# A change to a kernel

A Trainium2 kernel in raw Bass for eight cores. Each change is traced through the code before it is run; then its result is given, and at the end why.

## The inputs

From the reference program:

~~~python
kernel_name = 'mk_metaformer_d1_conv_nchw384_898b98'
~~~

The reference program's inputs, by name, type and shape, before any split over the cores:

~~~text
x: float32 [4, 384, 64, 64]
L0_conv_ln_w: float32 [96]
L0_conv_ln_b: float32 [96]
L0_conv_w_qkv: float32 [128, 96]
L0_conv_bn1_g: float32 [128]
L0_conv_bn1_b: float32 [128]
L0_conv_bn1_m: float32 [128]
L0_conv_bn1_v: float32 [128]
L0_conv_w_proj: float32 [384, 384]
L0_conv_bn2_g: float32 [384]
L0_conv_bn2_b: float32 [384]
L0_conv_bn2_m: float32 [384]
L0_conv_bn2_v: float32 [384]
L0_ffn_c_fc_1: float32 [1536, 32]
L0_ffn_c_fc_2: float32 [1, 12]
L0_ffn_c_proj_1: float32 [32, 1536]
L0_ffn_c_proj_2: float32 [12, 1]
~~~

## The kernel

This version passes the check below. Parts that the changes do not touch are left out, as marked.

~~~python
from contextlib import ExitStack
from itertools import chain
import numpy as np
import concourse.bass as bass
from concourse import mybir
F32, F16, BF16 = mybir.dt.float32, mybir.dt.float16, mybir.dt.bfloat16
ALU = mybir.AluOpType
ACT = mybir.ActivationFunctionType
AX = mybir.AxisListType
ds = bass.ds
B, C, H, W = 4, 384, 64, 64
N = H * W
# ... lines 13 to 15 left out
P = 128
PD, QK = 96, 16
QKV = 2 * QK + PD
KT = C // P
CH = 512
NCH = N // CH
NG = OWN // CH
TPC = CH // P
SKIP = C - PD
NT = N // P
DFF, DR, DB = 1536, 32, 12
JT = DFF // P
# ... lines 28 to 31 left out
KPU = 2
NU = NT // KPU
# ... lines 34 to 41 left out
SCALE = QK ** -0.5
EXP_SHIFT = 10 / SCALE
FULL = (6, 12, 14)
POOL_LOW = tuple(i for i in range(NU) if i not in FULL)
NMX = TPC * NCH
HALF = NU // 2
SEGS = 2 * NG
# ... lines 49 to 60 left out
FINISH_STEPS = 4
SKIP_RELU_AT, SKIP_HIGH_AT = ((8, 9, 11, 12), (1, 4, 7, 10)), (13, 12)
LOW_SKIP_AT = 13
SHIFT_RESIDUAL_AT = {(3, 1): 0, (3, 5): 1, (3, 11): 2}
# ... lines 65 to 94 stand in the diff
    return 6 + s % 2
SHIFT_COL = 400
def unit_no(g, i):
    return g * NU + i - HALF
def unit_at(n):
    return divmod(n + HALF, NU)
UNITS = NG * NU - HALF
def low_no(gq, i):
    return sum(unit_no(g, j) >= 0 and (g, j) <= (gq, i) for g in range(gq + 1) for j in POOL_LOW)
def slot_before(gq, i):
    g, j = (gq, i - RING) if i >= RING else (gq - 1, i - RING + NU)
    return (g, j) if g >= 0 and unit_no(g, j) >= 0 else None
def max_tiles_at(n):
    s, u = 1 + n // HALF, n % HALF
    tiles = []
    for seg in (s + 1, s + 2):
        if 2 <= seg < SEGS:
# ... lines 112 to 116 left out
            first = sum(quotas[:at]) + (MAX_AHEAD if seg == 2 else 0)
            tiles += [(seg, idx) for idx in range(first, first + quotas[at])]
    return tiles
assert sorted(tile for n in range(UNITS) for tile in max_tiles_at(n)) == [
    (seg, idx) for seg in range(2, SEGS) for idx in range(MAX_AHEAD if seg == 2 else 0, SEG_MAX)]
def max_tile_of(seg, idx):
    t, c = divmod(idx, EARLY_CHUNKS)
# ... lines 124 to 126 left out
assert all(kt // TPC < EARLY_CHUNKS or kt // TPC >= NCH - 2 for i in FULL for kt in (KPU * i, KPU * i + 1))
def build(nc, A):
    ctx = ExitStack()
    with ctx:
        def sb(name, shape, dt=F32):
            return ctx.enter_context(nc.sbuf_tensor(name, shape, dt))
        def sem(name):
            return ctx.enter_context(nc.semaphore(name))
# ... lines 135 to 142 left out
        wp_hi = sb("wp_hi", [P, KT, C], F16)
        wp_lo = sb("wp_lo", [P, KT, C], F16)
        wp_raw = sb("wp_raw", [P, KT, C])
        fc_raw = sb("fc_raw", [P, DFF])
        fc1 = sb("fc1", [3 * DR, DFF], F16)
        p1t = sb("p1t", [P, JT, DR])
        p2_row = sb("p2_row", [P, C])
        sum_parts = sb("sum_parts", [P, DR])
        fold = sb("fold", [P, C])
        gelu_scale = sb("gelu_scale", [P, 1])
        binv_row = sb("binv_row", [P, C])
        p2_parts = binv_row
        shift_row = sb("shift_row", [P, C])
        tops = sb("tops", [P, 4])
        top = sb("top", [P, 8])
        col_scale = sb("col_scale", [P, KT])
# ... lines 159 to 163 left out
        xm_hi = sb("xm_hi", [P, NG * TPC, C], F16)
        xm_lo = sb("xm_lo", [P, NG * TPC, C], F16)
        xtok = sb("xtok", [P, NCH, TPC, C])
        wide = sb("wide", [P, N])
        xch = wide[0:PD, :]
# ... lines 169 to 175 stand in the diff
        p_lo = pool32[:, 6144:8192].bitcast(F16).rearrange("p (r n) -> p r n", r=RING)
        gel = pool32[:, 0:JT * CH].rearrange("p (j n) -> p j n", j=JT)
        spread = pool32[:, JT * CH:JT * CH + TPC * C].rearrange("p (t c) -> p t c", t=TPC)
        early_p = pool32[:, 6144:8192].rearrange("p (r n) -> p r n", r=EARLY_RING)
# ... lines 180 to 203 left out
        ur = sb("ur", [P, TPC, DR])
        uf = sb("uf", [P, 2, TPC, DR])
        us = sb("us", [P, 2, TPC, 3 * DR], F16)
        uc = sb("uc", [3 * DR, 2, CH], F16)
        ztok = sb("ztok", [P, 2, TPC, DR])
# ... lines 209 to 211 left out
        bn2 = sb("bn2", [P, 2, KT])
# ... lines 213 to 216 left out
        raw_f = wp_lo[:, :, :].rearrange("p k c -> p (k c)").bitcast(F32)[:, 0:C]
        diag_bn = wp_hi[:, :, :].rearrange("p k c -> p (k c)").bitcast(F32)[:, 0:C].rearrange("p (k n) -> p k n", k=KT)
        bn_mean = xm_hi[:, (NG - 1) * TPC:NG * TPC, :].rearrange("p t c -> p (t c)").bitcast(F32)[:, 0:C]
# ... lines 220 to 222 left out
        ps = ctx.enter_context(nc.psum_tensor("ps", [P, 8, 512], F32))
        def bank16(b, dt):
            return ps[:, b, :].bitcast(dt)
        def full_values(kt):
            return vq[:, value_slot(kt // TPC), kt % TPC, 2 * QK:QKV + 1]
        def acc_tile(s, t):
            return ps[:, acc_bank(s), t * (PD + 1):(t + 1) * (PD + 1)]
        def acc_values(s):
            return ps[:, acc_bank(s), 0:TPC * (PD + 1)].rearrange("p (t n) -> p t n", t=TPC)
        def shift_bank(s):
            return SECOND_SHIFT_BANK if s == 1 else acc_bank(s)
        def shift_of(s, n):
            return ps[:, shift_bank(s), SHIFT_COL + n * TPC:SHIFT_COL + (n + 1) * TPC]
# ... lines 236 to 249 left out
        wp_ready = sem("wp_ready")
        shift_added = [sem(f"shift_added{q}") for q in range(NG)]
        p2_ready = sem("p2_ready")
# ... lines 253 to 291 left out
        half_kept = sem("half_kept")
        halves_joined = sem("halves_joined")
        rows_ready = sem("rows_ready")
        rows_copied = sem("rows_copied")
# ... lines 296 to 300 left out
        xt_ready = sem("xt_ready")
        xt_copied = sem("xt_copied")
        y_ready = sem("y_ready")
        x1_ready = sem("x1_ready")
# ... lines 305 to 310 left out
        u_split = sem("u_split")
        ut_ready = sem("ut_ready")
        ut_copied = sem("ut_copied")
        h_ready = sem("h_ready")
        g_ready = sem("g_ready")
        z_ready = sem("z_ready")
        z_copied = sem("z_copied")
        down_done = sem("down_done")
        zt_ready = sem("zt_ready")
        zt_copied = sem("zt_copied")
        result_ready = sem("result_ready")
        spread_pool = sem("spread_pool")
        out_dve = sem("out_dve")
        out_pool = sem("out_pool")
        stored = sem("stored")
        xtok_v = A["xtok"].rearrange("(t p) c -> p t c", p=P)
# ... lines 327 to 329 left out
        def _(sp):
            sp.dma_start(raw_qkv[:, :], A["w_qkv"]).then_inc(qkv_loaded, 16)
            sp.dma_start(ln[:, :], A["ln"].partition_broadcast(P)).then_inc(qkv_loaded, 16)
            for t in range(TPC):
                sp.dma_start(xtok[:, 0, t, :], xtok_v[:, t, :]).then_inc(first_arrived[t], 16)
            for j in range(NCH):
                sp.dma_start(xch[:, ds(j * CH, CH)], A["x"][:, ds(j * CH, CH)]).then_inc(x_arrived[j], 16)
                if j >= 1:
                    sp.dma_start(xtok[:, j, :, :], xtok_v[:, j * TPC:(j + 1) * TPC, :]).then_inc(x_arrived[j], 16)
# ... lines 339 to 344 left out
            loads = [
                (bn_mean, A["bn2_m"].partition_broadcast(P)), (shift_row[:, :], A["bn2_b"].partition_broadcast(P)),
                (sum_parts[:, :], A["sum_parts"]), (p2_row[:, :], A["p2_row"].partition_broadcast(P)),
                (fold[:, :], A["c2_row"].partition_broadcast(P)),
                (fc_raw[0:DR, :], A["fc1_t"]), (fc_raw[DR:2 * DR, :], A["fc1_t"]), (fc_raw[2 * DR:3 * DR, :], A["fc1_t"]),
                (p1t[:, 0:JT // 2, :], A["proj1_t"][0:DFF // 2].rearrange("(j p) a -> p j a", p=P)),
                (p1t[:, JT // 2:, :], A["proj1_t"][DFF // 2:].rearrange("(j p) a -> p j a", p=P)),
            ]
            assert (len(scale_loads), len(scale_loads) + len(loads)) == (N_SCALE_LOADS, N_LOADS)
            with nc.allow_non_contiguous_dma(reason="small vectors, once"):
                for dst, src in scale_loads:
# ... lines 356 to 362 stand in the diff
                    sp.wait_ge(out_dve, (q + 1 - RESULTS_POOL) * TPC)
                sp.dma_start(out_v[:, q * TPC:(q + 1) * TPC, :], xtok[:, q, :, :]).then_inc(stored, 16)
            for t in range(TPC):
                sp.wait_ge(out_dve, (NG - 1 - RESULTS_POOL) * TPC + t + 1)
                sp.dma_start(out_v[:, (NG - 1) * TPC + t, :], xtok[:, NG - 1, t, :]).then_inc(stored, 16)
            sp.wait_ge(stored, 16 * (NG - 1 + TPC))
        @block.tensor
        def _(pe):
            mm = pe.matmul
            def set_up_qkv():
                pe.wait_ge(w1_ready, 1)
                pe.transpose(ps[0:PD, SET_UP_BANK, 0:P], w1, ident[:, :])
                mm(ps[0:PD, SET_UP_BANK, P:P + 1], ident[:, 2 * QK:], sc[:, 3:4], start=True, stop=True)
                mm(ps[:, ROW_BANK, 0:P], ones[:, :], diag[:, :], start=True, stop=True).then_inc(set_pe, 1)
            def set_up_scales():
                pe.wait_ge(tau_ready, 1)
                pe.wait_ge(qkv_scaled, NCH - 1)
                for k in range(KT):
                    mm(ps[:, SCALE_BANK, k * P:(k + 1) * P], ones[:, :], diag_bn[:, k, :], start=True, stop=True)
                pe.transpose(ps[0:4, SCALE_BANK, SCALE_COL:SCALE_COL + P], tops[:, :], ident[:, :]).then_inc(set_pe, 1)
            def set_up_tops():
                pe.wait_ge(tops_ready, 1)
                pe.wait_ge(half_kept, 1)
                pe.wait_ge(rows_copied, 3)
                mm(ps[:, TOPS_BANK, 0:4], ones[0:4, :], diag_top, start=True, stop=True).then_inc(set_pe, 1)
            def qkv_products(j):
# ... lines 389 to 391 left out
                for t in range(TPC):
                    last = mm(ps[:, j % 2, t * QKV:(t + 1) * QKV], xch[:, j * CH + t * P:j * CH + (t + 1) * P], w_qkv[:, :],
                              start=True, stop=True)
                last.then_inc(qkv_ready, 1)
            def turn_stacks(j):
# ... lines 397 to 403 left out
                bk = bank16(2, BF16)
                for t in range(TPC):
                    last = pe.transpose(bk[0:NROW, t * P:(t + 1) * P], stk[:, j % 2, t, 0:NROW], ident_b[:, :])
                    if j < NG:
                        last = pe.transpose(bk[0:NSTK, CH + t * P:CH + (t + 1) * P], stk[:, j % 2, t, P:P + NSTK],
                                            ident_b[:, :])
                last.then_inc(stk_turned, 1)
            def max_tile(seg, idx):
# ... lines 412 to 414 left out
                mm(ps[:, MAX_BANKS[n % 2], :], qs[0:NSTK, ds(seg // 2 * CH + t * P, P)], ks[0:NSTK, c * CH:(c + 1) * CH],
                   start=True, stop=True).then_inc(mx_ready, 1)
            def first_max_tile(c, t):
# ... lines 418 to 421 left out
                mm(ps[:, MAX_BANKS[n % 2], :], qs[0:NSTK, t * P:(t + 1) * P], ks[0:NSTK, ds(c * CH, CH)],
                   start=True, stop=True).then_inc(mx_ready, 1)
            def max_rows(seg):
# ... lines 425 to 427 left out
                elif seg >= 2:
                    pe.wait_ge(half_kept, seg // 2)
# ... lines 430 to 432 left out
            def early_scores(kt):
                pe.wait_ge(rows_copied, 1)
                if kt >= 2:
                    pe.wait_ge(early_exp, kt - 1)
                mm(ps[:, EARLY_BANKS[kt % 2], :], ks[0:NROW, kt * P:(kt + 1) * P], qb[0:NROW, :],
                   start=True, stop=True).then_inc(early_scored, 1)
            def early_values(kt):
# ... lines 440 to 442 left out
                for t in range(TPC):
                    last = mm(acc_tile(0, t), early_p[:, kt % EARLY_RING, t * P:(t + 1) * P], full_values(kt),
                              start=(kt == 0 and t == 0), stop=(kt == EARLY_TILES - 1), skip_group_check=True)
                last.then_inc(early_summed, 1)
            def scores(n):
                g, i = unit_at(n)
                pe.wait_ge(rows_copied, 2 + n // HALF)
# ... lines 450 to 453 left out
                elif n == 1:
                    pe.wait_ge(early_exp, EARLY_TILES)
                for h in range(KPU):
                    kt = KPU * i + h
                    last = mm(ps[:, 2 * (i % 2) + h, :], ks[0:NROW, kt * P:(kt + 1) * P], qs[0:NROW, ds(g * CH, CH)],
                              start=True, stop=True)
                last.then_inc(st_ready, 1)
            def values(n, between):
# ... lines 462 to 467 left out
                if n % HALF == 0:
                    if s == 1:
                        pe.wait_ge(early_exp, EARLY_TILES)
                    elif s % 2 == 0:
                        pe.wait_ge(half_kept, g)
# ... lines 473 to 478 stand in the diff
                    kt = KPU * i + h
                    for t in range(TPC):
                        acc = acc_tile(s, t)
                        at = h * CH + t * P
                        first, final = n % HALF == 0 and h == 0 and t == 0, n % HALF == HALF - 1 and h == KPU - 1
                        if i in FULL:
                            last = mm(acc, p32[:, i % RING, at:at + P], full_values(kt),
                                      start=first, stop=final, skip_group_check=True)
                        else:
                            mm(acc, p_hi[:, i % RING, at:at + P], vs[:, kt, 0:PD + 1],
                               start=first, stop=False, skip_group_check=True)
                            mm(acc[:, 0:PD], p_hi[:, i % RING, at:at + P], vs[:, kt, VLO:VP],
                               start=False, stop=False, skip_group_check=True)
                            last = mm(acc, p_lo[:, i % RING, at:at + P], vs[:, kt, 0:PD + 1],
                                      start=False, stop=final, skip_group_check=True)
                last.then_inc(pv_done, 1)
            def unit(n, products):
                g, i = unit_at(n)
                s, u = 1 + n // HALF, n % HALF
                tiles = max_tiles_at(n)
                def next_max():
                    if tiles:
# ... lines 501 to 516 stand in the diff
                    for _ in range(EARLY_PRODUCTS):
                        next(products, None)
                if u == ROWS_AT and s + 1 < SEGS:
                    max_rows(s + 1)
            def turn_input(q, k, bank):
                if k == 0:
                    pe.wait_ge(post, (q + 1) * FINISH_STEPS)
# ... lines 524 to 534 stand in the diff
                    for t in range(TPC):
                        last = pe.transpose(bk[:, part * CH + t * P:part * CH + (t + 1) * P],
                                            src[:, q * TPC + t, k * P:(k + 1) * P], ident_h[:, :])
                last.then_inc(xt_ready, 1)
# ... lines 539 to 553 stand in the diff
                            last.then_inc(y_ready, 1)
# ... lines 555 to 608 stand in the diff
                    if q < NG:
                        up(q, j)
                    if n in LAST_TURN_AT:
                        turn_input(NG - 1, LAST_TURN_AT.index(n), TURN_BANK)
# ... lines 613 to 623 stand in the diff
            def phase_a():
                set_up_qkv()
                pe.wait_ge(w_qkv_ready, 1)
                qkv_products(0)
# ... lines 628 to 669 left out
                max_tile(2, 1)
                early_values(15)
                scores(1)
                max_tile(2, 2)
                max_tile(2, 3)
                scores(2)
            def phase_b():
                products = project(0)
                for n in range(UNITS):
                    unit(n, products)
            phase_a()
            phase_b()
            phase_c()
        @block.scalar
        def _(act):
            qkv_loads = [(bn1[:, :], A["bn1"]), (ident[:, :], A["ident"])]
            assert len(qkv_loads) + 2 == N_QKV_LOADS
# ... lines 687 to 693 stand in the diff
                act.activation(bias_qkv[:, :], ps[:, ROW_BANK, 0:P], ACT.Copy).then_inc(bias_ready, 1)
            def scale_qkv(j):
                s = value_slot(j)
                act.wait_ge(qkv_ready, j + 1)
# ... lines 698 to 703 left out
                for t in range(TPC):
                    last = act.activation(vq[:, s, t, 0:QKV], ps[:, j % 2, t * QKV:(t + 1) * QKV], ACT.Copy,
                                          scale=rstd[:, j, 1, t:t + 1])
                last.then_inc(qkv_scaled, 1)
                act.wait_ge(qkv_scaled, j + 1)
                act.activation(vs[:, ds(j * TPC, TPC), 0:PD], vq[:, s, :, 2 * QK:QKV], ACT.Copy).then_inc(v_hi, 1)
            def skip_tile(q, t):
# ... lines 711 to 714 left out
                last = act.activation(skip[:, t, :], xtok[:, q, t, PD:C], ACT.Relu,
                                      bias=skip_b[:, q, t:t + 1], scale=skip_s[:, q, t:t + 1])
                if t == TPC - 1:
                    last.then_inc(skip_f, 1)
            def skip_high(q):
# ... lines 720 to 722 left out
                act.activation(xm_hi[:, ds(q * TPC, TPC), PD:C], skip[:, :, :], ACT.Copy).then_inc(skip_hi, 1)
            def early_exponentials(kt):
# ... lines 725 to 727 left out
                act.activation(early_p[:, kt % EARLY_RING, :], ps[:, EARLY_BANKS[kt % 2], :], ACT.Exp,
                               scale=SCALE).then_inc(early_exp, 1)
            def stack_k(j):
# ... lines 731 to 734 left out
                for lo, n in ((0, 3), (3, 2), (5, 1)):
                    last = act.activation(stk[:, s, :, lo * QK:(lo + n) * QK].rearrange("p t (l c) -> p t l c", l=n),
                                          parts[:, s, :, 0:n, QK:2 * QK], ACT.Copy)
                last.then_inc(k_stacked, 1)
            def stack_q(j):
                s = j % 2
                for part, (lo, n) in enumerate(((0, 3), (3, 2), (5, 1))):
                    last = act.activation(stk[:, s, :, P + lo * QK:P + (lo + n) * QK].rearrange("p t (l c) -> p t l c", l=n),
                                          parts[:, s, :, part:part + 1, 0:QK].to_broadcast([P, TPC, n, QK]), ACT.Copy)
                last.then_inc(q_stacked, 1)
            def copy_stacks(j):
                act.wait_ge(stk_turned, j + 1)
                src = bank16(2, BF16)
                last = act.activation(ks[0:NROW, ds(j * CH, CH)], src[0:NROW, 0:CH], ACT.Copy)
                if j < NG:
                    last = act.activation(qs[0:NSTK, ds(j * CH, CH)], src[0:NSTK, CH:2 * CH], ACT.Copy)
                last.then_inc(stk_copied, 1)
                if j == 0:
                    act.wait_ge(stk_copied, 1)
                    act.activation(qb[0:NSTK, :], qs[0:NSTK, 0:CH], ACT.Copy)
            def exponentials(gq, i):
                n = unit_no(gq, i)
                scores = ps[:, 2 * (i % 2):2 * (i % 2) + 2, :]
                before = slot_before(gq, i)
# ... lines 759 to 761 left out
                if i in POOL_LOW:
                    act.activation(p_hi[:, i % RING, :].rearrange("p (h n) -> p h n", h=KPU), scores, ACT.Exp,
                                   scale=SCALE).then_inc(high_act, 1)
                if before and before[1] in POOL_LOW:
                    act.wait_ge(low_pool, low_no(*before))
                act.activation(p32[:, i % RING, :].rearrange("p (h n) -> p h n", h=KPU), scores, ACT.Exp,
                               scale=SCALE).then_inc(exp_done, 1)
            def half_factor(g):
                act.wait_ge(factor_ready, g + 1)
                if g >= 1:
                    act.wait_ge(half_kept, g)
                act.activation(factor[:, :], factor_log[:, :], ACT.Exp, scale=SCALE).then_inc(factor_done, 1)
            def unit(n):
# ... lines 775 to 778 left out
                if i in SKIP_RELU_AT[g > 0]:
                    skip_tile(g, SKIP_RELU_AT[g > 0].index(i))
                if i == SKIP_HIGH_AT[g > 0]:
                    skip_high(g)
                if (g, i) == WP_HIGH_AT:
                    act.wait_ge(wp_scaled, 1)
                    act.activation(wp_hi[:, :, :], wp_raw[:, :, :], ACT.Copy, scale=top[:, 5:6]).then_inc(wp_high, 1)
                if (g, i) == FC_HIGH_AT:
                    act.activation(fc1[:, :], fc_raw[0:3 * DR, :], ACT.Copy, scale=top[0:3 * DR, 7:8]).then_inc(fc_high, 1)
                if (g, i) == FOLD_SCALE_AT:
# ... lines 789 to 821 stand in the diff
            scale_qkv(0)
            for j in range(EARLY_CHUNKS):
                stack_k(j)
                stack_q(j)
# ... lines 826 to 853 left out
            for n in range(UNITS):
                unit(n)
            act.activation(table[:, :], ones[:, 0:1], ACT.Gelu)
            phase_c()
        @block.vector
        def _(v):
# ... lines 860 to 864 left out
            def set_up_identities():
                link(v.tensor_copy(ident_h[:, :], ident[:, :]))
                link(v.tensor_copy(ident_b[:, :], ident[:, :]))
                v.sem_inc(identities_ready, 1)
# ... lines 869 to 874 left out
            def center_qkv():
                v.wait_ge(qkv_loaded, 16 * N_QKV_LOADS)
                link(v.tensor_scalar(bvar[:, 0:1], bn1[:, 3:4], BN_EPS, None, ALU.add))
                v.sem_inc(bn_var_ready, 1)
# ... lines 879 to 886 left out
            def set_up_qkv():
# ... lines 888 to 898 left out
                v.sem_inc(w1_ready, 1)
            def copy_column():
                v.wait_ge(w_qkv_ready, 1)
                link(v.tensor_copy(col_scale[0:PD, 0:1], ps[0:PD, SET_UP_BANK, P:P + 1]))
# ... lines 903 to 905 left out
            def set_up_scales():
# ... lines 907 to 917 left out
                v.sem_inc(tau_ready, 1)
            def set_up_tops():
# ... lines 920 to 923 left out
                v.sem_inc(tops_ready, 1)
            def set_up_bounds():
# ... lines 926 to 933 left out
                v.sem_inc(set_up, 1)
            def late_set_up(at):
# ... lines 936 to 946 left out
                if at == WP_LOW_AT:
                    v.wait_ge(wp_high, 1)
                    v.scalar_tensor_tensor(wp_lo[:, :, :], wp_raw[:, :, :], top[:, 5:6], wp_hi[:, :, :],
                                           ALU.mult, ALU.subtract).then_inc(wp_ready, 1)
                if at == FC_LOW_AT:
                    v.wait_ge(fc_high, 1)
                    v.scalar_tensor_tensor(fc1[DR:2 * DR, :], fc_raw[DR:2 * DR, :], top[DR:2 * DR, 7:8], fc1[DR:2 * DR, :],
                                           ALU.mult, ALU.subtract).then_inc(wp_ready, 1)
                if at == FOLD_AT:
# ... lines 956 to 958 left out
                    v.sem_inc(fold_top, 1)
                    v.tensor_tensor(gelu_scale[:, :], top[:, 6:7], sc[:, 8:9], ALU.mult).then_inc(wp_ready, 1)
                    v.tensor_tensor(p2_parts[:, :].rearrange("p (a b) -> p a b", b=DB),
                                    p2_row[:, :].rearrange("p (a b) -> p a b", b=DB),
                                    sum_parts[:, :].unsqueeze(2).to_broadcast([P, DR, DB]), ALU.mult).then_inc(p2_ready, 1)
# ... lines 964 to 975 left out
            def moments(j):
                s = j % 2
                v.wait_ge(a_stat, j * 2 + 1)
                v.sem_inc(passed, 1)
# ... lines 980 to 992 left out
            def max_tile(seg, idx):
# ... lines 994 to 996 left out
                v.tensor_reduce(mxp[:, t, c:c + 1], ps[:, MAX_BANKS[n % 2], :], AX.X, ALU.max).then_inc(mx_free, 1)
            def first_max_tile(c, t):
                n = c * TPC + t
                v.wait_ge(mx_ready, n + 1)
                v.tensor_reduce(mxp[:, t, c:c + 1], ps[:, MAX_BANKS[n % 2], :], AX.X, ALU.max).then_inc(mx_free, 1)
# ... lines 1002 to 1021 left out
            def max_rows(seg):
# ... lines 1023 to 1025 left out
                v.tensor_copy(to, bank16(shift_bank(seg), BF16)[0:3, 0:CH]).then_inc(rows_copied, 1)
            def keep_half(g):
# ... lines 1028 to 1033 left out
                v.tensor_tensor(half_sum, acc_values(2 * g), factor[:, :].unsqueeze(2).to_broadcast([P, TPC, PD + 1]),
                                ALU.mult).then_inc(half_kept, 1)
            def join_halves(g):
                v.wait_ge(half_kept, g + 1)
                v.wait_ge(pv_done, unit_no(g + 1, 0))
                v.tensor_tensor(acc_values(2 * g + 1), acc_values(2 * g + 1), half_sum, ALU.add).then_inc(halves_joined, 1)
            def finish_group(g, step):
                at = ds(g * TPC, TPC)
                s = 2 * g + 1
                if step == 0:
# ... lines 1044 to 1053 left out
                if step == 1:
                    v.wait_ge(post, g * FINISH_STEPS + 2)
                    v.tensor_scalar(xm_hi[:, at, 0:PD], acc_values(s)[:, :, 0:PD], 0.0, None, ALU.max).then_inc(post, 1)
                if step == 2:
                    v.wait_ge(post, g * FINISH_STEPS + 3)
                    v.scalar_tensor_tensor(xm_lo[:, at, 0:PD], acc_values(s)[:, :, 0:PD], 0.0, xm_hi[:, at, 0:PD],
                                           ALU.max, ALU.subtract).then_inc(post, 1)
# ... lines 1061 to 1068 stand in the diff
                    keep_half(g)
                if s % 2 == 0 and u in FINISH_AT:
                    finish_group(g - 1, FINISH_AT.index(u))
                if s + 1 < SEGS:
                    if u == ROWS_AT - 1:
                        max_parts(s + 1)
# ... lines 1075 to 1095 stand in the diff
                v.wait_ge(x1_ready, q * TPC + t + 1)
                v.bn_stats(cst[:, q % 2, t, :], xtok[:, q, t, :]).then_inc(c_stat, 1)
                if t >= 1:
                    fold_tile(q, t - 1)
            def tile_moments(q, t):
                v.wait_ge(c_stat, q * TPC + t + 1)
                v.sem_inc(passed, 1)
                v.bn_aggr(cmv[:, q % 2, t, :], cst[:, q % 2, t, :]).then_inc(c_moments, 1)
            def fold_tile(q, t):
# ... lines 1105 to 1107 left out
                v.scalar_tensor_tensor(cent[:, t, :], xtok[:, q, t, :], cmv[:, q % 2, t, 0:1], fold[:, :],
# ... lines 1109 to 1112 left out
            def normalise(q):
                tile_moments(q, TPC - 1)
                v.wait_ge(c_moments, (q + 1) * TPC)
                v.tensor_scalar(cvar[:, q % 2, :], cmv[:, q % 2, :, 1], LN_FFN_EPS, None, ALU.add).then_inc(c_var, 1)
                fold_tile(q, TPC - 1)
            def split_u(q):
                s = q % 2
                v.wait_ge(c_rstd, q + 1)
                v.wait_ge(folded, (q + 1) * TPC)
                v.tensor_tensor(uf[:, s, :, :], ur[:, :, :],
                                crstd[:, s, :].unsqueeze(2).to_broadcast([P, TPC, DR]), ALU.mult).then_inc(u_split, 1)
                v.wait_ge(u_split, q * 4 + 1)
                v.tensor_copy(us[:, s, :, 0:DR], uf[:, s, :, :]).then_inc(u_split, 1)
                v.tensor_copy(us[:, s, :, DR:2 * DR], uf[:, s, :, :]).then_inc(u_split, 1)
                v.wait_ge(u_split, q * 4 + 2)
                v.tensor_tensor(us[:, s, :, 2 * DR:3 * DR], uf[:, s, :, :], us[:, s, :, 0:DR],
                                ALU.subtract).then_inc(u_split, 1)
            def copy_u(q):
                v.wait_ge(ut_ready, q + 1)
                v.tensor_copy(uc[:, q % 2, :], bank16(u_bank(q), F16)[0:3 * DR, 0:CH]).then_inc(ut_copied, 1)
            def copy_zt(q):
                v.wait_ge(zt_ready, q + 1)
                v.tensor_copy(ztok[:, q % 2, :, :].rearrange("p t a -> p (t a)"),
                              ps[:, TURN_BANK, Z_AT:Z_AT + TPC * DR]).then_inc(zt_copied, 1)
# ... lines 1137 to 1157 stand in the diff
            def stats(j):
                sums(j)
                moments(j)
                input_variance(j)
# ... lines 1162 to 1165 left out
            def phase_b():
# ... lines 1167 to 1170 left out
                for n in range(UNITS):
# ... lines 1172 to 1203 left out
        def _(g):
# ... lines 1205 to 1246 left out
            def low_skip(j):
                tiles = ds(j * TPC, TPC)
                g.wait_ge(skip_hi, j + 1)
                g.tensor_tensor(xm_lo[:, tiles, PD:C], skip[:, :, :], xm_hi[:, tiles, PD:C],
                                ALU.subtract).then_inc(skip_lo, 1)
            def shift_residual(q):
                g.wait_ge(shift_step, 1)
                g.wait_ge(skip_f, q + 1)
                g.dma_start(xtok[:, q, :, :], shift_row[:, :].unsqueeze(1).to_broadcast([P, TPC, C]),
                            accum_op=ALU.add).then_inc(shift_added[q], 16)
            def results(q):
                g.wait_ge(zt_copied, q + 1)
                if q >= 1:
                    g.wait_ge(out_pool, q * TPC)
                for t in range(TPC):
                    g.tensor_tensor(spread[:, t, :].rearrange("p (a b) -> p a b", b=DB), p2_row[:, :].rearrange("p (a b) -> p a b", b=DB),
                                    ztok[:, q, t, :].unsqueeze(2).to_broadcast([P, DR, DB]), ALU.mult).then_inc(spread_pool, 1)
                for t in range(TPC):
                    g.wait_ge(spread_pool, q * TPC + t + 1)
                    g.tensor_tensor(xtok[:, q, t, :], spread[:, t, :], xtok[:, q, t, :], ALU.add).then_inc(out_pool, 1)
            def rstd_c(q, s):
                g.wait_ge(c_var, q + 1)
                g.tensor_tensor(crstd[:, s, :], cvar[:, s, :], expo[:, 0:TPC], ALU.pow).then_inc(c_rstd, 1)
            def low_part(n):
                gq, i = unit_at(n)
                if n == 0:
                    g.wait_ge(early_summed, EARLY_TILES)
                g.wait_ge(high_act, low_no(gq, i))
# ... lines 1275 to 1299 left out
            split_qk(7)
            low_v(6)
            low_v(7)
            for n in range(UNITS):
# ... lines 1304 to 1320 stand in the diff
            "L0_conv_bn2_v": "bn2_v", "L0_ffn_c_fc_1": "c_fc_1", "L0_ffn_c_fc_2": "c_fc_2",
            "L0_ffn_c_proj_1": "c_proj_1", "L0_ffn_c_proj_2": "c_proj_2"}
def shape_constants():
    return {"ident": np.eye(P, dtype=np.float32), "sum_parts": np.tile(np.eye(DR, dtype=np.float32), (P // DR, 1))}
def kernel(**inputs):
# ... lines 1326 to 1328 left out
    shared["w_proj_t"] = np.ascontiguousarray(shared.pop("w_proj").T)
    shared["fc1_t"] = np.ascontiguousarray(shared["c_fc_1"].T)
    shared["proj1_t"] = np.ascontiguousarray(shared.pop("c_proj_1").T)
    shared["c2_row"] = np.concatenate([shared.pop("c_fc_2").reshape(DB)] * DR)
    shared["p2_row"] = np.concatenate([shared.pop("c_proj_2").reshape(DB)] * DR)
    shared["bn1"] = np.ascontiguousarray(np.stack([shared.pop(f"bn1_{v}") for v in "gbmv"], axis=1))
    shared["ln"] = np.concatenate([shared.pop("ln_w"), shared.pop("ln_b")])
    shared.update(shape_constants())
    x = np.asarray(inputs["x"]).reshape(B, C, N)
    in_maps = []
    for core in range(CORES):
        image, half = divmod(core, SHARES)
# ... lines 1341 to 1346 left out
    aps["out"] = nc.dram_tensor("out_0", (OWN, C), F32, kind="ExternalOutput").ap()
    build(nc, aps)
    r = run_bass_kernel_spmd(nc, in_maps, core_ids=list(range(CORES)))
    out = np.empty((B, C, N), np.float32)
    for core in range(CORES):
        image, half = divmod(core, SHARES)
        out[image, :, half * OWN:(half + 1) * OWN] = r.results[core]["out_0"].T
    return out.reshape(B, C, H, W)
~~~

## The check

Each version is built for the chip and then run in the instruction-level simulator with its race detector on. The run must end, and the outputs must be finite and agree with the reference within bounds. A version can fail by a data race, a semaphore race, a deadlock, NaN or inf, wrong values, a read of memory that it has not written, or a refusal by the build. The simulator fills memory that was never written with NaN and refuses most reads of bytes that still belong to an earlier tile.

## Change 1, to the kernel above

~~~diff
--- before.py
+++ after.py
@@ -65,30 +65,35 @@
 N_QKV_LOADS, N_SCALE_LOADS, N_LOADS = 4, 4, 14
 TOPS_ROW_AT, BOUNDS_AT = (0, 13), (0, 14)
 TERMS = 3 * KT
-PRODUCTS_AHEAD = (6, 6, 6, 0)
-PRODUCTS_AT = [5] * 6 + [2] * 2 + [5, 5, 4, 3] + [2] * 6 + [3] * 6 + [3] * 3
-assert sum(PRODUCTS_AHEAD) + sum(PRODUCTS_AT) == (NG - 1) * TPC * TERMS
-DOWN_AFTER, Z_COPY_AFTER, Z_TURN_AFTER, LAST_TURN_AT = 6, 15, 19, (8, 10, 11)
-EARLY_TURNS = {4: (0, 0, 5), 5: (0, 1, 4), 6: (0, 2, 5), 11: (1, 0, 6), 12: (1, 1, 6), 13: (1, 2, 6)}
-EARLY_PRODUCTS, PRODUCTS_FROM = 6, 7
-EARLY_OUT = (9, 10, 12, 13)
-NORMALISE_AT, SPLIT_AT = 14, 15
+PAIRS = JT // 2
+PRODUCTS_AHEAD = (6, 6, 0, 0)
+PRODUCTS_AT = [5] * PAIRS + [5] * PAIRS
+assert sum(PRODUCTS_AHEAD) + sum(PRODUCTS_AT) == 2 * TPC * TERMS
+DOWN_AFTER, Z_COPY_AFTER, Z_TURN_AT, LAST_TURN_AT = 3, 8, 14, (2, 3, 4)
+EARLY_TURNS = {4: ((0, 0, 5),), 5: ((0, 1, 4), (1, 0, 7)), 6: ((0, 2, 5), (1, 1, 7)), 7: ((1, 2, 7),)}
+TURN_NO = {(0, 0): 0, (0, 1): 1, (1, 0): 2, (0, 2): 3, (1, 1): 4, (1, 2): 5}
+TURN_AFTER = {(0, 2): (0, 0), (1, 1): (1, 0), (1, 2): (1, 1)}
+THIRD_TURN_AT = NU - 2
+EARLY_PRODUCTS, PRODUCTS_FROM = 8, 7
+EARLY_OUT = {9: (0, 0), 10: (0, 1), 11: (0, 2), 12: (0, 3), 13: (1, 0), 14: (1, 1), 15: (1, 2)}
+NORMALISE_AT, SPLIT_AT = 12, 14
 WP_SCALED_AT, WP_HIGH_AT, WP_LOW_AT, SHIFT_AT = (1, 10), (1, 13), (2, 10), (2, 13)
 FC_HIGH_AT, FC_LOW_AT, FOLD_AT, FOLD_SCALE_AT = (2, 14), (3, 4), (3, 5), (3, 7)
-UP_BANKS = (0, 1, 2)
-Z_BANK = 3
-TILE_BANKS = (4, 5, 6)
+TURN_BANKS = (0, 1, 2)
+UP_BANKS = (0, 2)
+Z_BANK = 6
+TILE_BANKS = (4, 5)
 TURN_BANK = 7
 Z_AT = CH // 2
-RESULTS_POOL = 2
+RESULTS_POOL = 1
 MAX_BANKS = (4, 5)
 ROW_BANK, SET_UP_BANK = 3, 7
 SCALE_BANK, TOPS_BANK, SCALE_COL = 0, 6, C
 SECOND_SHIFT_BANK = 1
-def tile_bank(q, t):
-    return TILE_BANKS[t % 2] if q == 0 else TILE_BANKS[((q - 1) * TPC + t) % len(TILE_BANKS)]
-def result_bank(q, t):
-    return TILE_BANKS[((NG - 1 + q - RESULTS_POOL) * TPC + t) % len(TILE_BANKS)]
+def tile_bank(t):
+    return TILE_BANKS[t % len(TILE_BANKS)]
+def turn_no(q, k):
+    return TURN_NO[q, k] if q < 2 else q * KT + k
 def u_bank(q):
     return Z_BANK if q == 0 else TURN_BANK
 def acc_bank(s):
@@ -169,7 +174,7 @@
         cent = wide[:, 0:TPC * C].rearrange("p (t c) -> p t c", t=TPC)
         xc = [half_kb.bitcast(F16).rearrange("p (k a n) -> p k a n", k=KT, a=2)
               for half_kb in (wide[:, TPC * C:2 * TPC * C], fc_raw[:, :])]
-        zs = wide[:, 3072:3584]
+        zs = [wide[:, 3072:3584], wide[:, 3584:4096]]
         pool32 = sb("pool32", [P, 8192])
         p32 = pool32[:, 0:RING * UW].rearrange("p (r n) -> p r n", r=RING)
         p_hi = pool32[:, 4096:6144].bitcast(F16).rearrange("p (r n) -> p r n", r=RING)
@@ -356,7 +361,7 @@
                     sp.dma_start(dst, src).then_inc(scales_loaded, 16)
                 for dst, src in loads:
                     sp.dma_start(dst, src).then_inc(w_loaded, 16)
-            for q in range(NG - 1):
+            for q in (1, 0, 2):
                 if q < RESULTS_POOL:
                     sp.wait_ge(out_pool, (q + 1) * TPC)
                 else:
@@ -473,6 +478,8 @@
                         pe.wait_ge(set_up, 1)
                     else:
                         pe.wait_ge(post, g * FINISH_STEPS)
+                        if g == NG - 1:
+                            pe.wait_ge(xt_copied, len(TURN_NO))
                 for h in range(KPU):
                     if h == 1:
                         between()
@@ -501,16 +508,17 @@
                         max_tile(*tiles.pop(0))
                 if (g, i) == TOPS_ROW_AT:
                     set_up_tops()
-                if g == NG - 1 and i in EARLY_TURNS:
-                    turn_input(*EARLY_TURNS[i])
+                if g == NG - 1:
+                    for turn in EARLY_TURNS.get(i, ()):
+                        turn_input(*turn)
                 next_max()
                 if n + LEAD < UNITS:
                     scores(n + LEAD)
                 next_max()
-                if n == UNITS - 1:
+                if (g, i) == (NG - 1, THIRD_TURN_AT):
                     pe.wait_ge(exp_done, UNITS)
                     for k in range(KT):
-                        turn_input(2, k, UP_BANKS[k])
+                        turn_input(2, k, TURN_BANKS[k])
                 values(n, next_max)
                 next_max()
                 if g == NG - 1 and i >= PRODUCTS_FROM:
@@ -524,11 +532,11 @@
                     pe.wait_ge(skip_lo, q + 1)
                 if q == 0 and k == 0:
                     pe.wait_ge(mx_free, SEGS * SEG_MAX)
-                if q == 0 and k == 2:
-                    pe.wait_ge(xt_copied, 1)
-                if q == 1 and k == 0:
-                    pe.wait_ge(half_kept, NG)
-                if q == 1 or q == NG - 1:
+                if (q, k) == (1, 0):
+                    pe.wait_ge(rows_copied, SEGS)
+                if (q, k) in TURN_AFTER:
+                    pe.wait_ge(xt_copied, TURN_NO[TURN_AFTER[q, k]] + 1)
+                if q == NG - 1:
                     pe.wait_ge(xt_copied, q * KT + k)
                 bk = bank16(bank, F16)
                 for part, src in ((0, xm_hi), (1, xm_lo)):
@@ -539,15 +547,13 @@
             def project(q):
                 terms = [(part, k, w) for k in range(KT) for part, w in ((0, wp_hi), (0, wp_lo), (1, wp_hi))]
                 for t in range(TPC):
-                    bk = ps[:, tile_bank(q, t), 0:C]
+                    bk = ps[:, tile_bank(t), 0:C]
                     for n, (part, k, w) in enumerate(terms):
                         if n == 0:
-                            pe.wait_ge(xt_copied, (q + 1) * KT)
+                            pe.wait_ge(xt_copied, turn_no(q, KT - 1) + 1)
                             if q == 0:
                                 pe.wait_ge(wp_ready, 1)
-                            if q == 0 and t >= 2 or q == 1 and t < 2:
-                                pe.wait_ge(x1_ready, q * TPC + t - 1)
-                            elif (q, t) > (1, 2):
+                            if (q, t) > (0, 1):
                                 pe.wait_ge(x1_ready, q * TPC + t + 1 - len(TILE_BANKS))
                         last = mm(bk, xc[q % 2][:, k, part, t * P:(t + 1) * P], w[:, k, :], start=(n == 0), stop=(n == TERMS - 1))
                         if n == TERMS - 1:
@@ -555,54 +561,64 @@
                         yield
             def turn_u(q):
                 pe.wait_ge(u_split, (q + 1) * 4)
+                if q == 0:
+                    pe.wait_ge(half_kept, NG)
                 if q >= 1:
                     pe.wait_ge(xt_copied, NG * KT)
+                if q == NG - 1:
+                    pe.wait_ge(zt_copied, 1)
                 for t in range(TPC):
                     last = pe.transpose(bank16(u_bank(q), F16)[0:3 * DR, t * P:(t + 1) * P], us[:, q % 2, t, :], ident_h[:, :])
                 last.then_inc(ut_ready, 1)
             def up(q, j):
-                n = q * JT + j
+                n = q * PAIRS + j
                 if j == 0:
                     pe.wait_ge(ut_copied, q + 1)
                     pe.wait_ge(wp_ready, 2)
-                if n < len(UP_BANKS):
-                    pe.wait_ge(xt_copied, 2 * KT + n + 1)
-                pe.wait_ge(g_ready, n + 1)
-                mm(ps[:, UP_BANKS[n % len(UP_BANKS)], :], fc1[:, j * P:(j + 1) * P], uc[:, q % 2, :], start=True, stop=True
-                   ).then_inc(h_ready, 1)
+                if n == 0:
+                    pe.wait_ge(xt_copied, 2 * KT + 2)
+                elif n == 1:
+                    pe.wait_ge(xt_copied, 3 * KT)
+                else:
+                    pe.wait_ge(g_ready, n - 1)
+                for h in range(2):
+                    last = mm(ps[:, UP_BANKS[n % 2] + h, :], fc1[:, (2 * j + h) * P:(2 * j + h + 1) * P], uc[:, q % 2, :],
+                              start=True, stop=True)
+                last.then_inc(h_ready, 1)
             def down(q, r):
-                pe.wait_ge(g_ready, q * JT + 4 * r + 4 + len(UP_BANKS))
+                pe.wait_ge(g_ready, q * PAIRS + 2 * r + 2)
                 if r == 0 and q >= 1:
                     pe.wait_ge(z_copied, q)
                 for c in range(4):
                     last = mm(ps[c * DR:(c + 1) * DR, Z_BANK, :], p1t[:, 4 * r + c, :], gel[:, 4 * r + c, :],
                               start=(r == 0), stop=(r == JT // 4 - 1), tile_position=(0, c * DR))
                 last.then_inc(down_done, 1)
+            def result(q, t):
+                n = (q - RESULTS_POOL) * TPC + t
+                pe.wait_ge(z_copied, q + 1)
+                if n == 0:
+                    pe.wait_ge(p2_ready, 1)
+                if n < len(TILE_BANKS):
+                    pe.wait_ge(x1_ready, NG * TPC + n + 1 - len(TILE_BANKS))
+                else:
+                    pe.wait_ge(out_dve, n + 1 - len(TILE_BANKS))
+                mm(ps[:, tile_bank(t), 0:C], zs[q % 2][:, t * P:(t + 1) * P], p2_parts[:, :], start=True, stop=True
+                   ).then_inc(result_ready, 1)
             def turn_z(q):
                 pe.wait_ge(z_copied, q + 1)
-                if q >= RESULTS_POOL:
-                    if q == RESULTS_POOL:
-                        pe.wait_ge(p2_ready, 1)
-                    for t in range(TPC):
-                        n = NG * TPC + (q - RESULTS_POOL) * TPC + t
-                        if n - len(TILE_BANKS) < NG * TPC:
-                            pe.wait_ge(x1_ready, n + 1 - len(TILE_BANKS))
-                        else:
-                            pe.wait_ge(out_dve, n + 1 - len(TILE_BANKS) - NG * TPC)
-                        last = mm(ps[:, result_bank(q, t), 0:C], zs[:, t * P:(t + 1) * P], p2_parts[:, :], start=True, stop=True)
-                        last.then_inc(result_ready, 1)
-                    return
-                if q >= 1:
-                    pe.wait_ge(zt_copied, q)
-                for t in range(TPC):
-                    last = mm(ps[:, TURN_BANK, Z_AT + t * DR:Z_AT + (t + 1) * DR], zs[:, t * P:(t + 1) * P], sum_parts[:, :],
-                              start=True, stop=True)
+                for t in range(TPC):
+                    last = mm(ps[:, TURN_BANK, Z_AT + t * DR:Z_AT + (t + 1) * DR], zs[q % 2][:, t * P:(t + 1) * P],
+                              sum_parts[:, :], start=True, stop=True)
                 last.then_inc(zt_ready, 1)
             def phase_c():
-                products = chain(*(project(q) for q in range(1, NG)))
-                for n in range(NG * JT + Z_TURN_AFTER - JT + 1):
-                    q, j = divmod(n, JT)
+                products = chain(project(2), project(3))
+                results = [(q, t) for q in range(RESULTS_POOL, NG - 1) for t in range(TPC)]
+                for n in range(NG * PAIRS + DOWN_AFTER - 1):
+                    q, j = divmod(n, PAIRS)
                     if j == 0 and q < NG:
+                        if q == NG - 1:
+                            result(*results.pop(0))
+                            result(*results.pop(0))
                         turn_u(q)
                         for _ in range(PRODUCTS_AHEAD[q]):
                             next(products)
@@ -613,11 +629,16 @@
                     if n < len(PRODUCTS_AT):
                         for _ in range(PRODUCTS_AT[n]):
                             next(products)
-                    done, step = divmod(n - DOWN_AFTER, 4)
+                    done, step = divmod(n - DOWN_AFTER, 2)
                     if step == 0 and 0 <= done < NG * JT // 4:
                         down(*divmod(done, JT // 4))
-                    if n >= Z_TURN_AFTER and (n - Z_TURN_AFTER) % JT == 0:
-                        turn_z((n - Z_TURN_AFTER) // JT)
+                    if n == Z_TURN_AT:
+                        turn_z(0)
+                    if n >= (NG - 1) * PAIRS and results:
+                        result(*results.pop(0))
+                assert not results
+                for t in range(TPC):
+                    result(NG - 1, t)
             def first_maxima(c, first, count):
                 for t in range(first, first + count):
                     first_max_tile(c, t)
@@ -687,7 +708,6 @@
             with nc.allow_non_contiguous_dma(reason="small vectors, once"):
                 for dst, src in qkv_loads:
                     act.dma_start(dst, src).then_inc(qkv_loaded, 16)
-            act.sem_inc(g_ready, len(UP_BANKS))
             def copy_weights():
                 act.wait_ge(set_pe, 1)
                 act.activation(w_qkv[:, :], ps[0:PD, SET_UP_BANK, 0:P], ACT.Copy).then_inc(w_qkv_ready, 1)
@@ -789,33 +809,34 @@
                     act.wait_ge(fold_top, 1)
                     act.activation(fold[:, :], fold[:, :], ACT.Copy, scale=sc[:, 9:10]).then_inc(fold_scaled, 1)
             def gelu(q, j):
-                n = q * JT + j
+                n = q * PAIRS + j
                 act.wait_ge(h_ready, n + 1)
-                if q >= 1 and j % 4 == 0:
-                    act.wait_ge(down_done, (q - 1) * (JT // 4) + j // 4 + 1)
-                act.activation(gel[:, j, :], ps[:, UP_BANKS[n % len(UP_BANKS)], :], ACT.Gelu, scale=gelu_scale[:, 0:1]).then_inc(g_ready, 1)
+                if q >= 1 and j % 2 == 0:
+                    act.wait_ge(down_done, (q - 1) * (JT // 4) + j // 2 + 1)
+                act.activation(gel[:, 2 * j:2 * j + 2, :], ps[:, UP_BANKS[n % 2]:UP_BANKS[n % 2] + 2, :], ACT.Gelu,
+                               scale=gelu_scale[:, 0:1]).then_inc(g_ready, 1)
             def copy_z(q):
                 act.wait_ge(down_done, (q + 1) * (JT // 4))
-                if 1 <= q <= RESULTS_POOL:
-                    act.wait_ge(zt_ready, q)
-                if q > RESULTS_POOL:
-                    act.wait_ge(result_ready, (q - RESULTS_POOL) * TPC)
-                act.activation(zs[:, :], ps[:, Z_BANK, :], ACT.Copy).then_inc(z_copied, 1)
+                if q == 2:
+                    act.wait_ge(zt_ready, 1)
+                if q == 3:
+                    act.wait_ge(result_ready, TPC)
+                act.activation(zs[q % 2], ps[:, Z_BANK, :], ACT.Copy).then_inc(z_copied, 1)
             def copy_turned(q, k, bank):
                 act.wait_ge(xt_ready, q * KT + k + 1)
                 act.activation(xc[q % 2][:, k, :, :].rearrange("p a n -> p (a n)"), bank16(bank, F16),
                                ACT.Copy).then_inc(xt_copied, 1)
             def phase_c():
                 for k in range(KT):
-                    copy_turned(2, k, UP_BANKS[k])
-                for n in range(NG * JT + Z_COPY_AFTER - JT + 1):
-                    q, j = divmod(n, JT)
+                    copy_turned(2, k, TURN_BANKS[k])
+                for n in range(NG * PAIRS + Z_COPY_AFTER - PAIRS + 1):
+                    q, j = divmod(n, PAIRS)
                     if q < NG:
                         gelu(q, j)
                     if n in LAST_TURN_AT:
                         copy_turned(NG - 1, LAST_TURN_AT.index(n), TURN_BANK)
-                    if n >= Z_COPY_AFTER and (n - Z_COPY_AFTER) % JT == 0:
-                        copy_z((n - Z_COPY_AFTER) // JT)
+                    if n >= Z_COPY_AFTER and (n - Z_COPY_AFTER) % PAIRS == 0:
+                        copy_z((n - Z_COPY_AFTER) // PAIRS)
             act.wait_ge(set_dve, 1)
             act.activation(table[:, :], ones[:, 0:1], ACT.Exp)
             copy_weights()
@@ -1061,8 +1082,9 @@
             def unit(n):
                 g, i = unit_at(n)
                 s, u = 1 + n // HALF, n % HALF
-                if g == NG - 1 and i in EARLY_TURNS:
-                    copy_turned(*EARLY_TURNS[i])
+                if g == NG - 1:
+                    for turn in EARLY_TURNS.get(i, ()):
+                        copy_turned(*turn)
                 for tile in max_tiles_at(n):
                     max_tile(*tile)
                 if s % 2 == 1 and u == KEEP_AT:
@@ -1075,21 +1097,23 @@
                     if u == ROWS_AT:
                         max_rows(s + 1)
                 late_set_up((g, i))
+                if g == NG - 1 and i == SPLIT_AT:
+                    split_u(0)
                 if g == NG - 1 and i in EARLY_OUT:
-                    residual(0, EARLY_OUT.index(i))
+                    residual(*EARLY_OUT[i])
                 if g == NG - 1 and i == NORMALISE_AT:
                     normalise(0)
-                if g == NG - 1 and i == SPLIT_AT:
-                    split_u(0)
             def copy_turned(q, k, bank):
-                v.wait_ge(xt_ready, q * KT + k + 1)
+                v.wait_ge(xt_ready, turn_no(q, k) + 1)
+                if (q, k) == (1, 0):
+                    v.wait_ge(wp_ready, 2)
                 v.tensor_copy(xc[q % 2][:, k, :, :].rearrange("p a n -> p (a n)"),
                               bank16(bank, F16)).then_inc(xt_copied, 1)
             def residual(q, t):
                 if t == 0:
                     v.wait_ge(shift_added[q], 16)
                 v.wait_ge(y_ready, q * TPC + t + 1)
-                v.scalar_tensor_tensor(xtok[:, q, t, :], ps[:, tile_bank(q, t), 0:C], top[:, 4:5],
+                v.scalar_tensor_tensor(xtok[:, q, t, :], ps[:, tile_bank(t), 0:C], top[:, 4:5],
                                        xtok[:, q, t, :], ALU.mult, ALU.add).then_inc(x1_ready, 1)
                 if t >= 1:
                     tile_moments(q, t - 1)
@@ -1137,21 +1161,24 @@
             def results(q):
                 for t in range(TPC):
                     v.wait_ge(result_ready, (q - RESULTS_POOL) * TPC + t + 1)
-                    v.tensor_tensor(xtok[:, q, t, :], ps[:, result_bank(q, t), 0:C], xtok[:, q, t, :],
+                    v.tensor_tensor(xtok[:, q, t, :], ps[:, tile_bank(t), 0:C], xtok[:, q, t, :],
                                     ALU.add).then_inc(out_dve, 1)
             def phase_c():
                 copy_u(0)
                 for step in range(len(FINISH_AT)):
                     finish_group(NG - 1, step)
-                for q in range(1, NG):
-                    for t in range(TPC):
-                        residual(q, t)
-                        if t == 0 and q >= 2:
-                            copy_u(q - 1)
+                residual(1, 3)
+                normalise(1)
+                for q in range(2, NG):
+                    residual(q, 0)
+                    split_u(q - 1)
+                    residual(q, 1)
+                    copy_u(q - 1)
+                    residual(q, 2)
+                    residual(q, 3)
                     normalise(q)
-                    if q >= 2:
-                        copy_zt(q - 2)
-                    split_u(q)
+                copy_zt(0)
+                split_u(NG - 1)
                 copy_u(NG - 1)
                 for q in range(RESULTS_POOL, NG):
                     results(q)
@@ -1304,17 +1331,18 @@
                 gq, i = unit_at(n)
                 if i in POOL_LOW:
                     low_part(n)
+                if (gq, i) == (NG - 1, NORMALISE_AT + 1):
+                    rstd_c(0, 0)
                 if i == LOW_SKIP_AT:
                     low_skip(gq)
                 if (gq, i) in SHIFT_RESIDUAL_AT:
                     shift_residual(SHIFT_RESIDUAL_AT[gq, i])
             shift_residual(NG - 1)
-            rstd_c(0, 0)
             rstd_c(1, 1)
             rstd_c(2, 0)
+            rstd_c(3, 1)
+            g.wait_ge(u_split, NG * 4)
             results(0)
-            rstd_c(3, 1)
-            results(1)
 _WEIGHTS = {"L0_conv_ln_w": "ln_w", "L0_conv_ln_b": "ln_b", "L0_conv_w_qkv": "w_qkv",
             "L0_conv_bn1_g": "bn1_g", "L0_conv_bn1_b": "bn1_b", "L0_conv_bn1_m": "bn1_m", "L0_conv_bn1_v": "bn1_v",
             "L0_conv_w_proj": "w_proj", "L0_conv_bn2_g": "bn2_g", "L0_conv_bn2_b": "bn2_b", "L0_conv_bn2_m": "bn2_m",
~~~

### Trace

1. The hunks in order.
- Constants: `PAIRS`=6, new product counts, turn tables, `UP_BANKS` (0,2), `Z_BANK` 6, `TILE_BANKS` (4,5), `RESULTS_POOL` 1.
- `zs`: two buffers in `wide`.
- SP: stores in order 1, 0, 2.
- PE `values`: extra wait on `xt_copied`.
- PE `unit`: several turns per unit; turns of group 2 at i=14.
- `turn_input`, `project`: waits renumbered.
- `turn_u`, `up`, `down`, `result`, `turn_z`, `phase_c`: pairs of hidden blocks.
- ACT: `g_ready` preset removed, paired `gelu`, `copy_z` alternating.
- DVE: turned copies, residuals and splits reordered.
- Pool: `rstd_c(0,0)` moved into unit 13, a wait on `u_split`.

2. Sizes. NG=4, TPC=4, KT=3, TERMS=9, NU=16, HALF=8, UNITS=56. Unit (3,i) is n=40+i, so i=0..7 is s=6 (bank 6) and i=8..15 is s=7 (bank 7). The assert gives 12+60 = 72 = 2*4*9. No tensor grows: `zs[1]` is `wide[:, 3584:4096]`, last used visibly as `xch` by the qkv products of phase A.

3. Turn numbering. PE issues (0,0) at i=4; (0,1),(1,0) at 5; (0,2),(1,1) at 6; (1,2) at 7. `TURN_NO` gives 0,1,2,3,4,5, the same order, and DVE copies in that order with `xt_ready >= turn_no+1`. Bank 5 is reused by (0,2) after `xt_copied >= 1`; bank 7 by (1,1) after 3 and by (1,2) after 5. All match.

4. Is bank 7 free at i=5? It held the sums of s=5 and the rows of segment 7. (1,0) waits `rows_copied >= 8`. The DVE row copy comes from columns that overlap the s=5 sums, so the sums were consumed before the rows were written. Can `max_rows(7)` still be ahead on PE? Phase A issues scores 1 and 2, so LEAD is 3, and scores(48) is issued at n=45, i=5, needing `rows_copied` 8; thus ROWS_AT is at most 4 and there is no cycle. Any later reader of `shift_of(7, ...)` lies in left-out lines; nothing printed reads it. values(48) then waits `xt_copied >= 6`, which covers all three bank-7 copies.

5. `xc[1]` lies on `fc_raw`. DVE's first copy there waits `wp_ready >= 2`; increment 1 is WP_LOW, increment 2 is FC_LOW at (3,4), itself behind `fc_high`. Both readers of `fc_raw` are done, and unit 4 precedes unit 5 on DVE, so the wait can be met.

6. Early products, 8 per unit from i=7: 8, 16, 24, 32, 40, 48, 56, 64, 72. Tile (0,2) starts at product 19 (i=9) and needs `x1_ready` 1, residual (0,0) at DVE i=9, whose tile ended at product 9 (i=8). Tile (1,0) starts at 37 (i=11) and needs 3, residual (0,2) at i=11 from product 27 (i=10). Tile (1,3) starts at 64 (i=14) and needs 6, residual (1,1) at i=14 from product 54 (i=13). That residual follows `split_u(0)`, which needs `c_rstd` 1 from Pool at i=13, which needs `c_var` 1 from DVE i=12, which needs product 36 (i=11). No backward edge appears.

7. At i=14 PE waits `exp_done >= 56` before values(54). scores(55) was issued at n=52. The exponential of (3,15) takes the slot of (3,11), whose values were issued at i=11 and whose Pool low part precedes Pool's `rstd_c`. Banks 0..2 are then no longer read. The q=2 copies overwrite `xc[0]`, but project(0) ended at i=11, and the Trainium skill's TensorE page says MATMULs complete in program order.

8. `ur` is single. `split_u(0)` at i=14 comes before residual (1,1), which holds the first fold of group 1; in phase C `split_u(q-1)` sits between residual (q,0) and (q,1). The later split steps wait on the increment of the step reading `ur`. `us[0]` is rewritten by `split_u(2)` after `copy_u(1)` has seen `ut_ready` 2, so the turn of group 0 is complete.

9. Phase C products accumulate to 11, 16, 21, 26, 31, 36, then 47 at n=6, up to 72 at n=11. Tile (2,1), product 10, needs `x1_ready` 8: residual (1,3), after `copy_u(0)` whose turn is at the head of n=0. Tile (2,3), product 28 (n=4), needs 10: residual (2,1), before DVE blocks in `copy_u(1)`. Tile (3,0), product 37 at n=6, needs 11: residual (2,2), after `copy_u(1)`, whose `turn_u(1)` is issued just ahead. Tile (3,3), product 64 (n=10), needs 14: residual (3,1), before `copy_u(2)`.

10. Hidden pairs. up 0 writes banks 0,1 after `xt_copied` 8; up 1 banks 2,3 after 9; up n waits `g_ready >= n-1`, that is gelu n-2 done, the same banks. Each matmul fills one 512-column bank and ACT reads two. Does removing the preset upset a count? down index d waits 2d+2, exactly its two pairs; index 0 runs at n=3, index 11 at n=25, the last trip. gelu 6 waits `down_done` 1 and gelu 22 waits 9, index 8 at n=19. Counts agree.

11. Bank 6: `turn_u(0)` waits `half_kept` 4; `copy_u(0)` is awaited by up 0 before any down. Down 3 at n=9 waits `z_copied` 1, which ACT issues after gelu 8. Bank 7: turn (3,0) waits `post` 16; `turn_u(1)` waits `xt_copied` 12; `turn_z(0)` at n=14 follows up(2,0), which waited `ut_copied` 3; `turn_u(3)` waits `zt_copied` 1. DVE reaches `copy_zt(0)` before `split_u(3)`, so the order holds.

12. Results. Eight entries: two at n=18, then one each at n=18..23. (1,0) waits `x1_ready` 15, the last residual on bank 4; (1,1) waits 16. (1,2) waits `out_dve` 1, and DVE must first pass `copy_u(3)`, whose turn precedes it. (2,0) at n=20 needs `z_copied` 3, from ACT after gelu 20, whose up has been issued. `copy_z(2)` waits `zt_ready` 1; `copy_z(3)` waits `result_ready` 4, all readers of `zs[1]`.

13. Tail. Pool waits `u_split` 16 after `rstd_c(3,1)`; `c_var` 4 precedes `split_u(3)` on DVE, so both finish. Stores wait `out_dve` 4, `out_pool` 4, `out_dve` 8, then 9..12; `stored` totals 16*7. `xt_copied` passes from DVE (1 to 6) to ACT (7 to 12) in order: turn (2,0) is issued after PE has waited for 6.

14. No fault follows from the printed lines. The riskiest access is the whole-bank turn of (1,0) into bank 7, closed by `pe.wait_ge(rows_copied, SEGS)` and, for what follows, `pe.wait_ge(xt_copied, len(TURN_NO))`. The forecast is a pass, with some doubt over unseen readers of the shift columns.

Verdict before the run: it passes the check (chance of passing: 82 in 100).

### Result

The version deadlocked.

~~~text
DeadlockException: Deadlock detected!
simulate(): machine quiescent with 19 timeline(s) still parked — deadlock:
  core 0 I-2282: parked on SemWait { wait: SyncWait { sync_type: semaphore, id: 188, ant_name: Some("u_split"), wait_mode: sem_ge_imm, wait_value: Some(4), wait_reg: None }, receive_overhead_ns: 12 }
  core 0 I-3098: parked on SemWait { wait: SyncWait { sync_type: semaphore, id: 191, ant_name: Some("h_ready"), wait_mode: sem_ge_imm, wait_value: Some(1), wait_reg: None }, receive_overhead_ns: 8 }
  core 0 I-3972: parked on SemWait { wait: SyncWait { sync_type: semaphore, id: 180, ant_name: Some("y_ready"), wait_mode: sem_ge_imm, wait_value: Some(5), wait_reg: None }, receive_overhead_ns: 7 }
[cut]
~~~

## Trying a fix

The printed part of the message, which is cut, shows PE at `turn_u(0)` (`u_split` 4), ACT at `gelu(0, 0)` (`h_ready` 1) and DVE at `residual(1, 0)` (`y_ready` 5). The change set `EARLY_PRODUCTS` to 8 over units 7 to 15, 72 products, put (1,0) to (1,2) into `EARLY_OUT`, and began phase C at `chain(project(2), project(3))`. But `phase_b` still has `products = project(0)`, which yields 36. After unit 11, `next(products, None)` returns `None` silently, so `project(1)` is never issued and `y_ready` stays at 4. DVE stops at unit 13, before `split_u(0)` at 14; PE and ACT follow. The repair must issue group 1 in phase B. Adding it in phase C would be too late, since `turn_u(0)` needs DVE past unit 13.

~~~diff
--- before.py
+++ after.py
@@ -696,5 +696,5 @@
                 scores(2)
             def phase_b():
-                products = project(0)
+                products = chain(project(0), project(1))
                 for n in range(UNITS):
                     unit(n, products)
~~~

The chain yields exactly 72 products in nine units, so tile (1,0) ends at product 45 in unit 12 and the residual of unit 13 can run. Tiles (1,1), (1,2) and (1,3) start behind `x1_ready` 4, 5 and 6, each supplied by an earlier residual. All four groups are now issued once. The remaining risk is a second fault in phase C or in left-out lines, such as a race on the reused banks or buffers, which the deadlock hid. Chance of passing: 85 in 100.

The patched version passed the check.

The run confirms the cure: phase B now issues group 1, and the simulator run ends with right values. The patched version was not run on a chip. The patch gives up no part of the change and adds no wait beyond those that `project` already holds, and the printed lines show no second place to mend. The try's "too late" is too wide: it holds for group 1 added to phase C's chain, which is pulled only after `turn_u(0)`, but not for products issued at the head of phase C, before that call.

## Why change 1 failed

A wait can be met only if the increments it counts are issued; the rule follows from the code and the message. Before the change, `EARLY_OUT` held only residuals of group 0, and phase C chained `project(q)` for q from 1, so `project(0)` was all that phase B needed. Its nine units pulled 6 each, 54 against 36, and the silent `next(products, None)` was harmless. A chip would hang as well: the Trainium skill's page on debugging hangs lists unsatisfiable semaphore waits as a cause (not run).

The trace in hindsight. Step 6 went wrong. It ran "8, 16, 24, 32, 40, 48, 56, 64, 72" and placed tile (1,0) at product 37 and (1,3) at 64, assuming that the phase B generator held 72 products. It never looked at `products = project(0)` in `phase_b`, a line that the change leaves alone. Step 7 even says "project(0) ended at i=11"; read with that line, it leaves phase B nothing after product 36.

Step 2 checked the 72 of the assert, but that total counts phase C's two groups, not the early ones. Step 9 relied on `residual (1,3)`, which DVE cannot reach in the failing version, so its chain, and the order that steps 10 to 13 build on it, hold only once `project(1)` is issued, as in the patched version. Step 14's "No fault follows" falls with them. Searching the printed code for callers of `project` would have shown group 1 missing.

To carry over. When a change moves work between phases that draw from generators, list which generator supplies each group and compare its yield with the pulls. A `next(gen, None)` hides a shortfall; here it surfaced only as a semaphore wait that nothing meets.
